# A change to a kernel

A Trainium2 kernel in raw Bass. Each change is traced through the code before it is run; then its result is given, and at the end why.

## The kernel

This version passes the check below. Parts that the changes do not touch are left out, as marked.

~~~python
import numpy as np
import concourse.bass as bass
from concourse import mybir
F32 = mybir.dt.float32
BF16 = mybir.dt.bfloat16
F16 = mybir.dt.float16
I32 = mybir.dt.int32
ALU = mybir.AluOpType
ACT = mybir.ActivationFunctionType
AX = mybir.AxisListType.X
P = 128
D = 128
J = 8
H = 2
JH = J // H
GE = P * J
W = 40
WW = 512
NT = 125
TC = 5
CN = NT * TC
QN = 8
QT = 4
QG = 4
HN = 50
CB = HN * QN
GW = QG * QN
DG = 10
HP = 10
NP_ = HN // HP
ROUND = 12582912.0
EPS = 1e-5
CH = (19, 8)
SQ = ((4, 15), (4,))
RT = ((6, 17), (6,))
def program(nc, x, src, dst, ea, eps, We, be, W1, b1, bn_g, bn_b, bn_rm, bn_rv, W2, b2, ln_g, ln_b,
            Wm, Wself, out):
    N = x.shape[0]
    E = src.shape[0]
    G = -(-E // GE)
    PAIRS = G // 2
    assert G == 2 * PAIRS and N % (2 * CN) == 0
    DUP = G * GE - E
    CPAIRS = N // (2 * CN)
    NW = -(-N // WW)
    NPAD = NW * WW
    assert NPAD >= N + W
    KT = E // P
    KREM = E - KT * P
    KC = -(-(KT + 1) // P)
    KPAD = KC * P
    KFULL = KT // P
    NQ = QG * G
    DC = 10
    assert HN * NT == N and DC * CN == N and DC * 2 * DG * GW >= N and NQ * QN >= N and KREM > 0
    x2_dram = nc.dram_tensor("x2_rows", (N, D), F32, kind="Internal").ap()
    counts = nc.dram_tensor("counts", (G, P, HN * GW), F16, kind="Internal").ap()
    from contextlib import ExitStack
    ctx = ExitStack()
    with ctx:
        def sb(name, shape, dt=F32):
            return ctx.enter_context(nc.sbuf_tensor(name, shape, dt))
        def ps(name, shape):
            return ctx.enter_context(nc.psum_tensor(name, shape, F32))
        def sem(name):
            return ctx.enter_context(nc.semaphore(name))
        acc = sb("acc", [P, NPAD])
        iota = sb("iota", [P, NPAD])
# ... lines 69 to 85 left out
        be3 = sb("be3", [3, D], BF16)
        ones3 = sb("ones3", [3, P], BF16)
        reg = sb("reg", [P, 5760])
        Rh = [reg[:, n * 800:(n + 1) * 800].bitcast(BF16).rearrange("p (t c) -> p t c", t=QT) for n in range(2)]
        cbuf = [reg[:, 1600 + b * 800:2400 + b * 800].bitcast(F16).rearrange("p (t n) -> p t n", t=HN)
                for b in range(2)]
        Lh = [reg[:, 3200 + n * 256:3456 + n * 256].bitcast(BF16).rearrange("p (t c) -> p t c", t=QT)
              for n in range(2)]
        ea_sb = [reg[:, 3712 + b * 1024:4736 + b * 1024].rearrange("p (j d) -> p j d", j=J) for b in range(2)]
        z = reg[0:NT, 0:2560].rearrange("p (s t d) -> p s t d", s=4, t=TC)
        rest = reg[0:NT, 2560:3840].rearrange("p (s t d) -> p s t d", s=2, t=TC)
        hT = reg[:, 3840:4465].rearrange("p (t n) -> p t n", t=TC)
        aT = reg[:, 4480:5105].rearrange("p (t n) -> p t n", t=TC)
        srci = [sb(f"srci{b}", [P, J], I32) for b in range(2)]
        dsti = [sb(f"dsti{b}", [P, J], I32) for b in range(2)]
        xg = [sb(f"xg{b}", [P, J, D]) for b in range(2)]
        mix = sb("mix", [P, 9600])
        parts = mix[0:NT, :].bitcast(BF16).rearrange("p (s t d) -> p s t d", s=3, t=HN)
        lo_all = mix[:, 0:KPAD]
        kk_all = mix[:, KPAD:2 * KPAD]
        bq_all = mix[:, 2 * KPAD:3 * KPAD]
        at = 3 * KPAD
        eaT = [mix[:, at + h * 512:at + h * 512 + 512].rearrange("p (j e) -> p j e", j=JH) for h in range(H)]
        at += 1024
        pre = [mix[:, at + h * 512:at + h * 512 + 512].rearrange("p (j e) -> p j e", j=JH) for h in range(H)]
        at += 1024
        msg = [mix[:, at + h * 512:at + h * 512 + 512].rearrange("p (j e) -> p j e", j=JH) for h in range(H)]
        assert at + 1024 <= 9600
        big = sb("big", [P, 12800])
        drow = big[:, 0:KPAD]
        srow = big[:, KPAD:2 * KPAD]
        drow_i, srow_i = drow.bitcast(I32), srow.bitcast(I32)
        drow_f = big[:, 2 * KPAD:3 * KPAD]
        srow_f = big[:, 3 * KPAD:4 * KPAD]
        iota8 = big[:, 4 * KPAD:4 * KPAD + NQ]
        below = big[:, 4 * KPAD + NQ:4 * KPAD + NQ + KC * NQ // 2].bitcast(BF16).rearrange("p (c q) -> p c q", c=KC)
        assert 4 * KPAD + NQ + KC * NQ // 2 <= 12800
        piece = [big[:, k * 1600:(k + 1) * 1600].bitcast(F16).rearrange("p (g t n) -> p g t n", g=DG, t=HP)
                 for k in range(NP_)]
        whot = big[:, 0:J * WW].rearrange("p (j w) -> p j w", j=J)
        ones_col = sb("ones_col", [P, 1], BF16)
        starts = sb("starts", [1, NQ], I32)
        starts_f = sb("starts_f", [1, NQ])
        tab = sb("tab", [P, CB], F16)
        tab0 = sb("tab0", [P, P], F16)
        key = [sb(f"key{n}", [P, 2, QT]) for n in range(2)]
        found = sb("found", [P, QT])
        fcol = sb("fcol", [P, 2])
        rel = sb("rel", [P, J])
        relm = sb("relm", [P, 2, J])
# ... lines 136 to 150 left out
        psC2 = ps("psC", [P, 8, D])
        psN = psC2
        psC = [psC2[:, 4 * n:4 * n + 4, :].rearrange("p a b -> p (a b)")[:, 0:CB] for n in range(2)]
        psS = [psM2[0:1, 4 * n:4 * n + 4, :].rearrange("p a b -> p (a b)")[:, 0:NQ // 2] for n in range(2)]
        s_const = sem("s_const")
        s_ioc = sem("s_ioc")
# ... lines 157 to 170 left out
        s_rel = sem("s_rel")
        s_hot = sem("s_hot")
        s_seg = sem("s_seg")
        s_acc = sem("s_acc")
# ... lines 175 to 194 left out
        e_nm = sem("e_nm")
        e_bl = sem("e_bl")
        e_cnt = sem("e_cnt")
        e_st = sem("e_st")
        c_key = sem("c_key")
        c_hot = sem("c_hot")
        c_mm = sem("c_mm")
# ... lines 202 to 219 left out
        s_through = sem("s_through")
        s_acc0 = sem("s_acc0")
# ... lines 222 to 227 left out
        block = ctx.enter_context(nc.Block())
        def later(value):
            return not isinstance(value, int) or value > 0
        def edges(t, off):
            return t[bass.ds(off, GE)].rearrange("(p j) -> p j", j=J)
        def attrs(off):
            return ea[bass.ds(off, GE), :].rearrange("(p j) d -> p (j d)", j=J)
        def group_offset(i, b, last):
            return E - GE if last and b == 1 else i * (2 * GE) + b * GE
        def node_rows(t, c):
            return t[bass.ds(c * CN, CN), :].rearrange("(t p) d -> p t d", p=NT)
        SMALL = 3 + 2 + 6 + 3 + 1
        @block.sync
        def _(sp):
            sp.wait_ge(e_clr, 2)
            cut = KFULL * P * P
            for rows_i, t in ((drow_i, dst), (srow_i, src)):
                sp.dma_start(rows_i[:, 0:KFULL * P].rearrange("p (c e) -> p c e", c=KFULL),
                             t[0:cut].rearrange("(c p e) -> p c e", p=P, e=P)).then_inc(e_row, 16)
                sp.dma_start(rows_i[0:KT - KFULL * P, KFULL * P:KPAD],
                             t[cut:KT * P].rearrange("(p e) -> p e", e=P)).then_inc(e_row, 16)
                sp.dma_start(rows_i[KT - KFULL * P:KT - KFULL * P + 1, KFULL * P:KFULL * P + KREM],
                             t[KT * P:E].rearrange("(o e) -> o e", o=1)).then_inc(e_row, 16)
            for k, w in enumerate((We, W1, W2)):
                sp.dma_start(wrow[:, k, :], w).then_inc(s_const, 16)
            sp.dma_start(Wm_sb[:, :], Wm).then_inc(s_const, 16)
            sp.dma_start(Ws_sb[:, :], Wself).then_inc(s_const, 16)
            for k, v in enumerate((b1, bn_g, bn_b, bn_rm, bn_rv)):
                sp.dma_start(cols[:, k:k + 1], v.rearrange("(p o) -> p o", o=1)).then_inc(s_const, 16)
            sp.dma_start(cols[:, 5:6], eps.rearrange("(a o) -> a o", o=1).broadcast_to([P, 1])).then_inc(s_const, 16)
            for k, v in enumerate((b2, ln_g, ln_b)):
                sp.dma_start(rows[:, k, :], v.rearrange("(o d) -> o d", o=1).broadcast_to([P, D])).then_inc(s_const, 16)
            sp.dma_start(be_row[:, 0, :], be.rearrange("(o d) -> o d", o=1)).then_inc(s_const, 16)
            sp.wait_ge(s_prep, 5)
            for k in range(3):
                sp.dma_start(be3[k:k + 1, :], be_part[0:1, k, :]).then_inc(s_be, 16)
            def load(i, b, last):
                off = group_offset(i, b, last)
                if later(16 * J * i):
                    sp.wait_ge(s_xg[b], 16 * J * i)
                sp.sem_inc(s_through, 1)
                if later(2 * i + b - 1):
                    sp.wait_ge(s_acc, 2 * i + b - 1)
                sp.dma_start(srci[b][:, :], edges(src, off)).then_inc(s_ix[b], 16)
                sp.dma_start(dsti[b][:, :], edges(dst, off)).then_inc(s_ea[b], 16)
                if later(H * i):
                    sp.wait_ge(s_tr[b], H * i)
                sp.dma_start(ea_sb[b][:, :, :].rearrange("p j d -> p (j d)"), attrs(off)).then_inc(s_ea[b], 16)
# ... lines 276 to 282 left out
            def general_loads(l, sp_off, g):
                if later(g * NW):
                    sp.wait_ge(g_acc[l], g * NW)
                sp.dma_start(srci[0][:, :], edges(src, sp_off)).then_inc(g_in[l], 16)
                sp.dma_start(dsti[0][:, :], edges(dst, sp_off)).then_inc(g_in[l], 16)
                if l == 0:
                    sp.dma_start(ea_sb[0][:, :, :].rearrange("p j d -> p (j d)"), attrs(sp_off)).then_inc(g_in[l], 16)
            def general(l):
                sp.wait_ge((s_flag, s_flag2)[l], 1)
                v = sp.value_load((flag, flag2)[l][0:1, 0:1], min_val=0, max_val=1)
                with sp.If(v == 1):
                    general_loads(l, 0, 0)
                    with sp.Fori(1, G - 1) as g:
                        general_loads(l, g * GE, g)
                    general_loads(l, E - GE, G - 1)
# ... lines 298 to 300 left out
                def step(i):
                    for b in range(2):
                        c = i * 2 + b
                        if later(16 * i):
                            sp.wait_ge(n_out[l][b], 16 * i)
                        sp.dma_start(xc[b][:, :, :], node_rows(source, c)).then_inc(n_x[l][b], 16)
                    for b in range(2):
                        c = i * 2 + b
                        sp.wait_ge(n_ch[l], c * CH[l] + CH[l])
                        sp.dma_start(node_rows(target, c), oc[b][:, :, :]).then_inc(n_out[l][b], 16)
# ... lines 311 to 318 left out
            def dense_loads(c):
                for h in range(2):
                    for k in range(NP_):
                        if later(c * (2 * NP_) + (h * NP_ + k - NP_ + 1)):
                            sp.wait_ge(p_us, c * (2 * NP_) + (h * NP_ + k - NP_ + 1))
                        sp.dma_start(piece[k][:, :, :, :],
                                     counts[bass.ds(c * (2 * DG) + h * DG, DG), :, k * HP * GW:(k + 1) * HP * GW]
                                     .rearrange("g p (t n) -> p g t n", t=HP)).then_inc(p_ld[k], 16)
# ... lines 327 to 333 left out
        def _(pool):
# ... lines 335 to 337 left out
            pool.memset(ones_col[:, :], 1.0).then_inc(s_ioc, 1)
            pool.wait_ge(s_ioc, 4)
            pool.affine_select(out=ident[:, :], in_=ident[:, :], compare_op=ALU.not_equal, fill=1.0, base=0,
                               pattern=[[-1, P]], channel_multiplier=1).then_inc(s_ioc, 1)
            pool.affine_select(out=keep[:, :], in_=keep[:, :], compare_op=ALU.is_ge, fill=0.0, base=-DUP,
                               pattern=[[1, J]], channel_multiplier=J).then_inc(s_ioc, 1)
            pool.iota(iota[:, :], [[1, NPAD]], base=0, channel_multiplier=0,
                      allow_small_or_imprecise_dtypes=True).then_inc(s_ioc, 1)
            pool.iota(iota8, [[QN, NQ]], base=0, channel_multiplier=0,
                      allow_small_or_imprecise_dtypes=True).then_inc(s_ioc, 1)
            pool.iota(tab[:, :], [[1, CB]], base=1, channel_multiplier=0,
                      allow_small_or_imprecise_dtypes=True).then_inc(s_ioc, 1)
            pool.iota(tab0[:, :], [[1, P]], base=0, channel_multiplier=0,
                      allow_small_or_imprecise_dtypes=True).then_inc(s_ioc, 1)
            def gather(table, idx, rows_, signal):
                pool.sem_inc(s_through, 1)
                for j in range(J):
                    pool.indirect_dma_start(rows_[:, j, :], None, table,
                                            bass.IndirectOffsetOnAxis(ap=idx[:, j:j + 1], axis=0)).then_inc(signal, 16)
            def group(i, b):
                pool.wait_ge(s_ix[b], 16 * i + 16)
                if later(H * i):
                    pool.wait_ge(s_pre[b], H * i)
                gather(x[:, :], srci[b], xg[b], s_xg[b])
# ... lines 362 to 366 left out
            def general(l, table):
                pool.wait_ge((s_flag, s_flag2)[l], 1)
                v = pool.value_load((flag, flag2)[l][0:1, 0:1], min_val=0, max_val=1)
                with pool.If(v == 1):
                    def group(g):
                        pool.wait_ge(g_in[l], g * (48 - 16 * l) + (48 - 16 * l))
                        if later(g * NW):
                            pool.wait_ge(g_acc[l], g * NW)
                        gather(table, srci[0], xg[0], g_xg[l])
                    group(0)
                    with pool.Fori(1, G) as g:
                        group(g)
# ... lines 379 to 402 left out
        def _(act):
            act.wait_ge(s_prep, 7)
            nc.scalar.activation(bn_t[:, 1:2], bn_t[:, 0:1], ACT.Sqrt).then_inc(s_bn, 1)
            for n_, (out_, ps_) in enumerate(((srow[:, 0:J * P], psT2[:, :, :]),
                                              (srow[:, J * P:KPAD], psC2[:, 0:KC - J, :]),
                                              (drow[:, 0:J * P], psM2[:, :, :]),
                                              (drow[:, J * P:KPAD], psT2[:, 0:KC - J, :]))):
                act.wait_ge(e_tr, n_ + 1)
                nc.scalar.copy(out_.rearrange("p (c e) -> p c e", e=P), ps_).then_inc(e_cp, 1)
            def group(i, b):
                g = i * 2 + b
                for h in range(H):
                    act.wait_ge(s_tr[b], H * i + h + 1)
                    if later(4 * i + 2 * b):
                        act.wait_ge(s_mm, 4 * i + 2 * b)
                    nc.scalar.copy(eaT[h][:, :, :], psT[h][:, :, :]).then_inc(s_eaT, 1)
                if later(16 * i):
                    act.wait_ge(c_st[b], 16 * i)
                for q in range(QG):
                    act.wait_ge(c_mm, g * QG + (q + 1))
                    nc.scalar.copy(cbuf[b][:, :, q * QN:(q + 1) * QN],
                                   psC[q % 2].rearrange("p (t n) -> p t n", t=HN)).then_inc(c_ev, 1)
                for h in range(H):
                    act.wait_ge(s_pre[b], H * i + h + 1)
                    if later(2 * i + b):
                        act.wait_ge(s_seg, 2 * i + b)
                    nc.scalar.activation(msg[h][:, :, :], pre[h][:, :, :], ACT.Relu).then_inc(s_msg, 1)
                act.wait_ge(c_ev, g * QG + QG)
                act.dma_start(counts[bass.ds(g, 1), :, :].rearrange("g p f -> (g p) f"),
                              cbuf[b][:, :, :].rearrange("p t n -> p (t n)")).then_inc(c_st[b], 16)
# ... lines 433 to 440 left out
                def general_group(g):
                    for h in range(H):
                        act.wait_ge(g_tr, g * H + (h + 1))
                        if later(g * H):
                            act.wait_ge(g_mm, g * H)
                        nc.scalar.copy(eaT[h][:, :, :], psT[h][:, :, :]).then_inc(g_eaT, 1)
                    for h in range(H):
                        act.wait_ge(g_pre, g * H + (h + 1))
                        if later(g * NW):
                            act.wait_ge(g_seg[0], g * NW)
                        nc.scalar.activation(msg[h][:, :, :], pre[h][:, :, :], ACT.Relu).then_inc(g_msg, 1)
# ... lines 452 to 454 left out
            def step(c):
                act.wait_ge(n_h1, c + 1)
                if later(c):
                    act.wait_ge(n_h2[0], c)
                nc.scalar.activation(aT[:, :, :], psT_node, ACT.Relu, bias=bn_bias[:, :],
                                     scale=bn_scale[:, :]).then_inc(n_a1, 1)
                for k in range(2):
                    act.wait_ge(n_ch[0], c * CH[0] + SQ[0][k])
                    nc.scalar.activation(z[:, 1, :, :], z[:, 0, :, :], ACT.Square).then_inc(n_sq[0], 1)
                    act.wait_ge(n_ch[0], c * CH[0] + RT[0][k])
                    nc.scalar.activation(st[:, 4, :], st[:, 3, :], ACT.Sqrt).then_inc(n_sq[0], 1)
# ... lines 466 to 468 left out
            def dense(c):
                for h in range(2):
                    act.wait_ge(p_us, c * (2 * NP_) + NP_ * (h + 1))
                    nc.scalar.copy(acc[:, bass.ds(c * (2 * DG * GW) + h * DG * GW, DG * GW)],
                                   psA[h][:, 0:DG * GW]).then_inc(p_ev, 1)
# ... lines 474 to 476 left out
            def step(c):
                act.wait_ge(n_xT[1], c + 1)
                if later(c):
                    act.wait_ge(n_h2[1], c)
                nc.scalar.copy(aT[:, :, :], psN_node).then_inc(n_aT, 1)
                act.wait_ge(n_ch[1], c * CH[1] + SQ[1][0])
                nc.scalar.activation(z[:, 1, :, :], z[:, 0, :, :], ACT.Square).then_inc(n_sq[1], 1)
                act.wait_ge(n_ch[1], c * CH[1] + RT[1][0])
                nc.scalar.activation(st[:, 4, :], st[:, 3, :], ACT.Sqrt).then_inc(n_sq[1], 1)
# ... lines 486 to 489 left out
        def _(dve):
            nc.vector.memset(drow_i, -1).then_inc(e_clr, 1)
            nc.vector.memset(srow_i, -1).then_inc(e_clr, 1)
            nc.vector.memset(acc[:, :], 0.0).then_inc(s_acc0, 1)
            nc.vector.memset(found[:, :], 0.0).then_inc(s_acc0, 1)
            nc.vector.memset(vmax[:, :], 0.0).then_inc(s_acc0, 1)
            nc.vector.memset(vmin[:, :], 0.0).then_inc(s_acc0, 1)
            dve.wait_ge(s_const, 16 * SMALL)
            n = [0]
            def prep(ins):
                n[0] += 1
                ins.then_inc(s_prep, 1)
                dve.wait_ge(s_prep, n[0])
# ... lines 503 to 513 left out
            prep(nc.vector.scalar_tensor_tensor(out=bn_bias[:, :], in0=bn_t[:, 3:4], scalar=bn_scale[:, :],
                                                in1=cols[:, 2:3], op0=ALU.mult, op1=ALU.add))
            dve.wait_ge(s_ioc, 10)
            prep(nc.vector.tensor_scalar(keep1[:, :], keep[:, :], -1.0, None, ALU.add))
            dve.wait_ge(s_wT, 1)
            for k, t in enumerate((WeT, W1T, W2T)):
                nc.vector.tensor_copy(t[:, :], psT[0][:, k, :]).then_inc(s_ready, 1)
            dve.wait_ge(s_acc0, 4)
            dve.wait_ge(e_row, 96)
            nc.vector.tensor_copy(srow_f, srow_i).then_inc(e_f, 1)
            nc.vector.tensor_copy(drow_f, drow_i).then_inc(e_f, 1)
            dve.wait_ge(e_f, 2)
            dve.wait_ge(s_ioc, 10)
            for c in range(KC):
                nc.vector.tensor_scalar(below[:, c, :], iota8, drow_f[:, c * P:c * P + 1], None,
                                        ALU.is_gt).then_inc(e_bl, 1)
            m = [0]
            def number(ins):
                m[0] += 1
                ins.then_inc(e_nm, 1)
                dve.wait_ge(e_nm, m[0])
            dve.wait_ge(e_cp, 2)
            number(nc.vector.tensor_scalar(lo_all, srow, 1.0 / NT, 0.5 / NT - 0.5, ALU.mult, ALU.add))
            number(nc.vector.tensor_scalar(kk_all, lo_all, ROUND, None, ALU.add))
            number(nc.vector.tensor_scalar(kk_all, kk_all, -ROUND, None, ALU.add))
            number(nc.vector.scalar_tensor_tensor(out=lo_all, in0=kk_all, scalar=-float(NT), in1=srow,
                                                  op0=ALU.mult, op1=ALU.add))
            dve.wait_ge(e_cp, 4)
            number(nc.vector.tensor_scalar(srow, drow, 1.0 / QN, 0.5 / QN - 0.5, ALU.mult, ALU.add))
            number(nc.vector.tensor_scalar(srow, srow, ROUND, None, ALU.add))
            number(nc.vector.tensor_scalar(bq_all, srow, -ROUND, None, ALU.add))
            number(nc.vector.scalar_tensor_tensor(out=drow, in0=bq_all, scalar=-float(QN), in1=drow,
                                                  op0=ALU.mult, op1=ALU.add))
            number(nc.vector.scalar_tensor_tensor(out=kk_all, in0=kk_all, scalar=float(QN), in1=drow,
                                                  op0=ALU.mult, op1=ALU.add))
            number(nc.vector.tensor_scalar(kk_all, kk_all, 1.0, None, ALU.add))
            dve.wait_ge(e_cnt, 1)
            for n_ in range(2):
                nc.vector.tensor_scalar(starts_f[:, n_ * (NQ // 2):(n_ + 1) * (NQ // 2)], psS[n_],
                                        -float(KPAD - KT), 0.0, ALU.add, ALU.max).then_inc(e_st, 1)
            dve.wait_ge(e_st, 2)
            nc.vector.tensor_scalar(starts[:, :], starts_f[:, :], float(KT + 1 - QT), None,
                                    ALU.min).then_inc(e_st, 1)
            dve.wait_ge(e_st, 3)
            def block(g, q):
                n_ = q % 2
                dve.sem_inc(s_through, 1)
                first = dve.value_load(starts[0:1, bass.ds(g * QG + q, 1)], min_val=0, max_val=KT + 1 - QT)
                if later(g * QG + (q - 1)):
                    dve.wait_ge(c_mm, g * QG + (q - 1))
                    dve.wait_ge(c_hot, g * QG + (q - 1))
                nc.vector.tensor_copy(key[n_][:, 0, :], lo_all[:, bass.ds(first, QT)]).then_inc(c_key, 1)
                nc.vector.scalar_tensor_tensor(out=key[n_][:, 1, :], in0=bq_all[:, bass.ds(first, QT)],
                                               scalar=iota[:, bass.ds(g * QG + q, 1)],
                                               in1=kk_all[:, bass.ds(first, QT)],
                                               op0=ALU.is_equal, op1=ALU.mult).then_inc(c_key, 1)
                dve.wait_ge(c_key, g * (3 * QG) + (3 * q + 2))
                nc.vector.scalar_tensor_tensor(out=found[:, :], in0=key[n_][:, 1, :], scalar=1.0, in1=found[:, :],
                                               op0=ALU.min, op1=ALU.add).then_inc(c_key, 1)
                for t in range(QT):
                    nc.vector.tensor_scalar(Lh[n_][:, t, :], tab0[:, :], key[n_][:, 0, t:t + 1], None, ALU.is_equal)
                    ins = nc.vector.tensor_scalar(Rh[n_][:, t, :], tab[:, :], key[n_][:, 1, t:t + 1], None,
                                                  ALU.is_equal)
                ins.then_inc(c_hot, 1)
                dve.wait_ge(c_key, g * (3 * QG) + (3 * q + 3))
            hot_in1 = iota[:, 0:W].unsqueeze(1).broadcast_to([P, J, W])
            def base_of(idx):
                dve.sem_inc(s_through, 1)
                return dve.value_load(idx[0:1, 0:1], min_val=0, max_val=N - 1)
            def masked(where, signal):
                nc.vector.tensor_mul(relm[:, 0, :], where, keep[:, :]).then_inc(signal, 1)
                dve.wait_ge(signal, 1)
                nc.vector.tensor_add(relm[:, 1, :], relm[:, 0, :], keep1[:, :]).then_inc(signal, 1)
                dve.wait_ge(signal, 2)
                return relm[:, 1, :]
            def add(g, b):
                base = base_of(dsti[b])
                dve.wait_ge(s_seg, g + 1)
                if later(g):
                    dve.wait_ge(s_acc, g)
                nc.vector.tensor_add(acc[:, bass.ds(base, W)], acc[:, bass.ds(base, W)],
                                     psA[0][:, 0:W]).then_inc(s_acc, 1)
            def group(i, b, last):
                g = i * 2 + b
                dve.wait_ge(s_ea[b], 32 * i + 32)
                base = base_of(dsti[b])
                if later(g):
                    dve.wait_ge(s_hot, g)
                nc.vector.tensor_scalar(rel[:, :], dsti[b][:, :], iota[:, bass.ds(base, 1)], None,
                                        ALU.subtract).then_inc(s_rel, 1)
                dve.wait_ge(s_rel, g * 3 + 1)
                nc.vector.tensor_tensor(vmax[:, :], vmax[:, :], rel[:, :], ALU.max).then_inc(s_rel, 1)
                nc.vector.tensor_tensor(vmin[:, :], vmin[:, :], rel[:, :], ALU.min).then_inc(s_rel, 1)
                dve.wait_ge(s_rel, g * 3 + 3)
                for q in range(QG):
                    block(g, q)
                    if q == 1:
                        if later(g):
                            add(g - 1, 1 - b)
                        where = masked(rel[:, :], s_mask) if last and b == 1 else rel[:, :]
                        nc.vector.tensor_tensor(hot[:, :, :], where.unsqueeze(2).broadcast_to([P, J, W]), hot_in1,
                                                ALU.is_equal).then_inc(s_hot, 1)
                dve.wait_ge(s_xg[b], 16 * J * i + 16 * J)
                if later(2 * g):
                    dve.wait_ge(s_msg, 2 * g)
                for h in range(H):
                    dve.wait_ge(s_mm, g * 2 + (h + 1))
                    nc.vector.tensor_add(pre[h][:, :, :], psM[h][:, :, :],
                                         xg[b][:, h * JH:(h + 1) * JH, :]).then_inc(s_pre[b], 1)
# ... lines 623 to 626 left out
                    group(i, b, False)
            for b in range(2):
                group(PAIRS - 1, b, True)
            add(G - 1, 1)
            k = [0]
            def chk(ins):
                k[0] += 1
                ins.then_inc(s_chk, 1)
                dve.wait_ge(s_chk, k[0])
# ... lines 636 to 670 left out
            def general(l):
                dve.wait_ge((s_flag, s_flag2)[l], 1)
                v = dve.value_load((flag, flag2)[l][0:1, 0:1], min_val=0, max_val=1)
                with dve.If(v == 1):
                    nc.vector.memset(acc[:, :], 0.0).then_inc(g_z[l], 1)
                    dve.wait_ge(g_z[l], 1)
                    general_group(l, 0, False)
                    with dve.Fori(1, G - 1) as g:
                        general_group(l, g, False)
                    general_group(l, G - 1, True)
                    dve.wait_ge(g_acc[l], G * NW)
# ... lines 682 to 686 left out
            def chain(l, c):
                k = [0]
                def link(ins):
                    k[0] += 1
                    ins.then_inc(n_ch[l], 1)
                    dve.wait_ge(n_ch[l], c * CH[l] + k[0])
                    return k[0]
                return link
            def per_row(col):
                return st[:, col, :].unsqueeze(2).broadcast_to([NT, TC, D])
# ... lines 697 to 708 left out
            def param(k):
                return rows[0:NT, k, :].unsqueeze(1).broadcast_to([NT, TC, D])
# ... lines 711 to 760 left out
        def _(pe):
# ... lines 762 to 773 left out
                    ins = nc.tensor.transpose(out_[:, c - c0, :], in_[:, c * P:(c + 1) * P], ident[:, :])
                ins.then_inc(e_tr, 1)
            pe.wait_ge(e_cp, 3)
            pe.wait_ge(e_bl, KC)
            for c in range(KC):
                for n_ in range(2):
                    ins = nc.tensor.matmul(psS[n_], ones_col[:, :], below[:, c, n_ * (NQ // 2):(n_ + 1) * (NQ // 2)],
                                           start=c == 0, stop=c == KC - 1)
            ins.then_inc(e_cnt, 1)
            pe.wait_ge(e_cp, 4)
            pe.wait_ge(e_st, 2)
            pe.wait_ge(s_be, 48)
            def block(g, q):
                pe.wait_ge(c_hot, g * QG + (q + 1))
                if later(g * QG + (q - 1)):
                    pe.wait_ge(c_ev, g * QG + (q - 1))
                for t in range(QT):
                    ins = nc.tensor.matmul(psC[q % 2], Lh[q % 2][:, t, :], Rh[q % 2][:, t, :], start=t == 0,
                                           stop=t == QT - 1)
                ins.then_inc(c_mm, 1)
            def transpose_group(b, signal):
                for h in range(H):
                    for j in range(JH):
                        ins = nc.tensor.transpose(psT[h][:, j, :], ea_sb[b][:, h * JH + j, :], ident[:, :])
                    ins.then_inc(signal, 1)
            def project(h, signal):
                nc.tensor.matmul(psM[h][:, :, :], ones3[:, :], be3[:, :].unsqueeze(1).broadcast_to([3, JH, D]),
                                 start=True, stop=False)
                for j in range(JH):
                    ins = nc.tensor.matmul(psM[h][:, j, :], eaT[h][:, j, :], WeT[:, :], start=False,
                                           stop=j == JH - 1)
                ins.then_inc(signal, 1)
            def group(i, b):
                g = i * 2 + b
                pe.wait_ge(s_ea[b], 32 * i + 32)
                if later(2 * g):
                    pe.wait_ge(s_eaT, 2 * g)
                transpose_group(b, s_tr[b])
                block(g, 0)
                if later(H * (i + b)):
                    pe.wait_ge(s_pre[1 - b], H * (i + b))
                for h in range(H):
                    pe.wait_ge(s_eaT, g * 2 + (h + 1))
                    project(h, s_mm)
                for q in range(1, QG):
                    block(g, q)
                pe.wait_ge(s_hot, g + 1)
                if later(g):
                    pe.wait_ge(s_acc, g)
                for h in range(H):
                    pe.wait_ge(s_msg, g * 2 + (h + 1))
                    for j in range(JH):
                        ins = nc.tensor.matmul(psA[0][:, 0:W], msg[h][:, j, :], hot[:, h * JH + j, :],
                                               start=h + j == 0, stop=h * JH + j == J - 1)
                ins.then_inc(s_seg, 1)
# ... lines 829 to 840 left out
                    def group(g):
                        if l == 0:
                            pe.wait_ge(g_in[l], g * 48 + 48)
                            if later(g * H):
                                pe.wait_ge(g_eaT, g * H)
                            transpose_group(0, g_tr)
                            if later(g * H):
                                pe.wait_ge(g_pre, g * H)
                            for h in range(H):
                                pe.wait_ge(g_eaT, g * H + (h + 1))
                                project(h, g_mm)
                            pe.wait_ge(g_msg, g * H + H)
                        else:
                            pe.wait_ge(g_xg[l], g * (16 * J) + 16 * J)
                        pe.sem_inc(s_through, 1)
                        with pe.Fori(0, NW) as w:
                            pe.wait_ge(g_hot[l], g * NW + w + 1)
                            for j in range(J):
                                rows_ = msg[j // JH][:, j % JH, :] if l == 0 else xg[0][:, j, :]
                                ins = nc.tensor.matmul(psA[0][:, :], rows_, whot[:, j, :], start=j == 0,
                                                       stop=j == J - 1)
                            ins.then_inc(g_seg[l], 1)
# ... lines 863 to 928 left out
_INS = ["x", "src", "dst", "edge_attr_128", "L0_gnn_eps", "L0_gnn_We", "L0_gnn_be", "L0_gnn_W1", "L0_gnn_b1",
        "L0_gnn_bn_g", "L0_gnn_bn_b", "L0_gnn_bn_rm", "L0_gnn_bn_rv", "L0_gnn_W2", "L0_gnn_b2", "L0_gnn_ln_g",
        "L0_gnn_ln_b", "L1_gnn_W", "L1_gnn_W_self"]
def kernel(**inputs):
# ... lines 933 to 936 left out
    for name in _INS:
# ... lines 938 to 941 left out
        args.append(nc.dram_tensor(f"in_{name}", a.shape, mybir.dt.from_np(a.dtype), kind="ExternalInput").ap())
    n = inputs["x"].shape[0]
    out = nc.dram_tensor("out_rows", (n, D), F32, kind="ExternalOutput").ap()
# ... lines 945 to 948 left out
~~~

## The check

Each version is built for the chip and then run in the instruction-level simulator with its race detector on. The run must end, and the outputs must be finite and agree with the reference within bounds. A version can fail by a data race, a semaphore race, a deadlock, NaN or inf, wrong values, a read of memory that it has not written, or a refusal by the build. The simulator fills memory that was never written with NaN and refuses most reads of bytes that still belong to an earlier tile.

## Change 1, to the kernel above

~~~diff
--- before.py
+++ after.py
@@ -20,7 +20,8 @@
 TC = 5
 CN = NT * TC
 QN = 8
-QT = 4
+QT = 3
+SH = 4
 QG = 4
 HN = 50
 CB = HN * QN
@@ -51,6 +52,11 @@
     KPAD = KC * P
     KFULL = KT // P
     NQ = QG * G
+    PLANE = 3 * KPAD
+    SE = P // SH
+    UPAD = SH * KPAD - (-(-E // SE))
+    UMAX = SH * (KT + 1 - QT) + SH - 1
+    SLOTS = 14
     DC = 10
     assert HN * NT == N and DC * CN == N and DC * 2 * DG * GW >= N and NQ * QN >= N and KREM > 0
     x2_dram = nc.dram_tensor("x2_rows", (N, D), F32, kind="Internal").ap()
@@ -86,14 +92,16 @@
         be3 = sb("be3", [3, D], BF16)
         ones3 = sb("ones3", [3, P], BF16)
         reg = sb("reg", [P, 5760])
-        Rh = [reg[:, n * 800:(n + 1) * 800].bitcast(BF16).rearrange("p (t c) -> p t c", t=QT) for n in range(2)]
+        Rh = [reg[:, n * 800:n * 800 + QT * CB // 2].bitcast(BF16).rearrange("p (t c) -> p t c", t=QT)
+              for n in range(2)]
         cbuf = [reg[:, 1600 + b * 800:2400 + b * 800].bitcast(F16).rearrange("p (t n) -> p t n", t=HN)
                 for b in range(2)]
-        Lh = [reg[:, 3200 + n * 256:3456 + n * 256].bitcast(BF16).rearrange("p (t c) -> p t c", t=QT)
+        Lh = [reg[:, 3200 + n * 256:3200 + n * 256 + QT * P // 2].bitcast(BF16).rearrange("p (c t) -> p c t", t=QT)
               for n in range(2)]
         ea_sb = [reg[:, 3712 + b * 1024:4736 + b * 1024].rearrange("p (j d) -> p j d", j=J) for b in range(2)]
         z = reg[0:NT, 0:2560].rearrange("p (s t d) -> p s t d", s=4, t=TC)
         rest = reg[0:NT, 2560:3840].rearrange("p (s t d) -> p s t d", s=2, t=TC)
+        below = [reg[:, n * NQ // 2:(n + 1) * NQ // 2].bitcast(BF16) for n in range(SLOTS)]
         hT = reg[:, 3840:4465].rearrange("p (t n) -> p t n", t=TC)
         aT = reg[:, 4480:5105].rearrange("p (t n) -> p t n", t=TC)
         srci = [sb(f"srci{b}", [P, J], I32) for b in range(2)]
@@ -101,9 +109,8 @@
         xg = [sb(f"xg{b}", [P, J, D]) for b in range(2)]
         mix = sb("mix", [P, 9600])
         parts = mix[0:NT, :].bitcast(BF16).rearrange("p (s t d) -> p s t d", s=3, t=HN)
-        lo_all = mix[:, 0:KPAD]
-        kk_all = mix[:, KPAD:2 * KPAD]
-        bq_all = mix[:, 2 * KPAD:3 * KPAD]
+        lo_f = mix[:, 0:KPAD]
+        kk_f = mix[:, KPAD:2 * KPAD]
         at = 3 * KPAD
         eaT = [mix[:, at + h * 512:at + h * 512 + 512].rearrange("p (j e) -> p j e", j=JH) for h in range(H)]
         at += 1024
@@ -112,24 +119,25 @@
         msg = [mix[:, at + h * 512:at + h * 512 + 512].rearrange("p (j e) -> p j e", j=JH) for h in range(H)]
         assert at + 1024 <= 9600
         big = sb("big", [P, 12800])
-        drow = big[:, 0:KPAD]
-        srow = big[:, KPAD:2 * KPAD]
+        num = big[:, 0:SH * PLANE // 2].bitcast(F16)
+        drow, srow, drow_f, srow_f = (acc[:, k * KPAD:(k + 1) * KPAD] for k in range(4))
         drow_i, srow_i = drow.bitcast(I32), srow.bitcast(I32)
-        drow_f = big[:, 2 * KPAD:3 * KPAD]
-        srow_f = big[:, 3 * KPAD:4 * KPAD]
-        iota8 = big[:, 4 * KPAD:4 * KPAD + NQ]
-        below = big[:, 4 * KPAD + NQ:4 * KPAD + NQ + KC * NQ // 2].bitcast(BF16).rearrange("p (c q) -> p c q", c=KC)
-        assert 4 * KPAD + NQ + KC * NQ // 2 <= 12800
+        assert 4 * KPAD <= NPAD and SH * PLANE // 2 <= 12800
         piece = [big[:, k * 1600:(k + 1) * 1600].bitcast(F16).rearrange("p (g t n) -> p g t n", g=DG, t=HP)
                  for k in range(NP_)]
         whot = big[:, 0:J * WW].rearrange("p (j w) -> p j w", j=J)
         ones_col = sb("ones_col", [P, 1], BF16)
+        iota16 = sb("iota16", [P, NQ], F16)
+        fb = sb("fb", [P, KC * SH])
         starts = sb("starts", [1, NQ], I32)
-        starts_f = sb("starts_f", [1, NQ])
+        starts_f = mix[0:1, 2 * KPAD:2 * KPAD + NQ]
+        starts_k = mix[0:1, 2 * KPAD + NQ:2 * KPAD + 2 * NQ]
+        starts_s = lo_f[0:1, 0:NQ]
+        bases = sb("bases", [1, G], I32)
         tab = sb("tab", [P, CB], F16)
-        tab0 = sb("tab0", [P, P], F16)
-        key = [sb(f"key{n}", [P, 2, QT]) for n in range(2)]
-        found = sb("found", [P, QT])
+        tab0 = sb("tab0", [P, P, QT], F16)
+        key = [sb(f"key{n}", [P, QG * QT]) for n in range(2)]
+        found = sb("found", [P, QG * QT])
         fcol = sb("fcol", [P, 2])
         rel = sb("rel", [P, J])
         relm = sb("relm", [P, 2, J])
@@ -195,6 +203,8 @@
         e_nm = sem("e_nm")
         e_bl = sem("e_bl")
         e_cnt = sem("e_cnt")
+        e_rot = sem("e_rot")
+        e_bs = sem("e_bs")
         e_st = sem("e_st")
         c_key = sem("c_key")
         c_hot = sem("c_hot")
@@ -248,6 +258,9 @@
                              t[cut:KT * P].rearrange("(p e) -> p e", e=P)).then_inc(e_row, 16)
                 sp.dma_start(rows_i[KT - KFULL * P:KT - KFULL * P + 1, KFULL * P:KFULL * P + KREM],
                              t[KT * P:E].rearrange("(o e) -> o e", o=1)).then_inc(e_row, 16)
+            sp.dma_start(bases[0:1, 0:G - 1], dst[0:(G - 1) * GE].rearrange("(g e) -> g e", e=GE)[:, 0:1]
+                         .rearrange("g o -> o g")).then_inc(e_bs, 16)
+            sp.dma_start(bases[0:1, G - 1:G], dst[E - GE:E - GE + 1].rearrange("(o e) -> o e", o=1)).then_inc(e_bs, 16)
             for k, w in enumerate((We, W1, W2)):
                 sp.dma_start(wrow[:, k, :], w).then_inc(s_const, 16)
             sp.dma_start(Wm_sb[:, :], Wm).then_inc(s_const, 16)
@@ -265,10 +278,9 @@
                 off = group_offset(i, b, last)
                 if later(16 * J * i):
                     sp.wait_ge(s_xg[b], 16 * J * i)
-                sp.sem_inc(s_through, 1)
-                if later(2 * i + b - 1):
-                    sp.wait_ge(s_acc, 2 * i + b - 1)
                 sp.dma_start(srci[b][:, :], edges(src, off)).then_inc(s_ix[b], 16)
+                if later(6 * i + 3 * b - 3):
+                    sp.wait_ge(s_rel, 6 * i + (3 * b - 3))
                 sp.dma_start(dsti[b][:, :], edges(dst, off)).then_inc(s_ea[b], 16)
                 if later(H * i):
                     sp.wait_ge(s_tr[b], H * i)
@@ -343,11 +355,11 @@
                                pattern=[[1, J]], channel_multiplier=J).then_inc(s_ioc, 1)
             pool.iota(iota[:, :], [[1, NPAD]], base=0, channel_multiplier=0,
                       allow_small_or_imprecise_dtypes=True).then_inc(s_ioc, 1)
-            pool.iota(iota8, [[QN, NQ]], base=0, channel_multiplier=0,
+            pool.iota(iota16[:, :], [[1, NQ]], base=0, channel_multiplier=0,
                       allow_small_or_imprecise_dtypes=True).then_inc(s_ioc, 1)
             pool.iota(tab[:, :], [[1, CB]], base=1, channel_multiplier=0,
                       allow_small_or_imprecise_dtypes=True).then_inc(s_ioc, 1)
-            pool.iota(tab0[:, :], [[1, P]], base=0, channel_multiplier=0,
+            pool.iota(tab0[:, :, :], [[1, P], [0, QT]], base=0, channel_multiplier=0,
                       allow_small_or_imprecise_dtypes=True).then_inc(s_ioc, 1)
             def gather(table, idx, rows_, signal):
                 pool.sem_inc(s_through, 1)
@@ -409,6 +421,12 @@
                                               (drow[:, J * P:KPAD], psT2[:, 0:KC - J, :]))):
                 act.wait_ge(e_tr, n_ + 1)
                 nc.scalar.copy(out_.rearrange("p (c e) -> p c e", e=P), ps_).then_inc(e_cp, 1)
+            act.wait_ge(e_nm, 14)
+            for sh in range(1, SH):
+                k = sh * SE
+                act.dma_start(num[0:P - k, sh * PLANE:(sh + 1) * PLANE], num[k:P, 0:PLANE]).then_inc(e_rot, 16)
+                act.dma_start(num[P - k:P, sh * PLANE:(sh + 1) * PLANE].rearrange("p (a k) -> p a k", a=3)[:, :, 0:KPAD - 1],
+                              num[0:k, 0:PLANE].rearrange("p (a k) -> p a k", a=3)[:, :, 1:KPAD]).then_inc(e_rot, 16)
             def group(i, b):
                 g = i * 2 + b
                 for h in range(H):
@@ -490,7 +508,6 @@
         def _(dve):
             nc.vector.memset(drow_i, -1).then_inc(e_clr, 1)
             nc.vector.memset(srow_i, -1).then_inc(e_clr, 1)
-            nc.vector.memset(acc[:, :], 0.0).then_inc(s_acc0, 1)
             nc.vector.memset(found[:, :], 0.0).then_inc(s_acc0, 1)
             nc.vector.memset(vmax[:, :], 0.0).then_inc(s_acc0, 1)
             nc.vector.memset(vmin[:, :], 0.0).then_inc(s_acc0, 1)
@@ -518,76 +535,101 @@
             dve.wait_ge(s_wT, 1)
             for k, t in enumerate((WeT, W1T, W2T)):
                 nc.vector.tensor_copy(t[:, :], psT[0][:, k, :]).then_inc(s_ready, 1)
-            dve.wait_ge(s_acc0, 4)
             dve.wait_ge(e_row, 96)
             nc.vector.tensor_copy(srow_f, srow_i).then_inc(e_f, 1)
             nc.vector.tensor_copy(drow_f, drow_i).then_inc(e_f, 1)
             dve.wait_ge(e_f, 2)
-            dve.wait_ge(s_ioc, 10)
-            for c in range(KC):
-                nc.vector.tensor_scalar(below[:, c, :], iota8, drow_f[:, c * P:c * P + 1], None,
-                                        ALU.is_gt).then_inc(e_bl, 1)
             m = [0]
             def number(ins):
                 m[0] += 1
                 ins.then_inc(e_nm, 1)
                 dve.wait_ge(e_nm, m[0])
+            number(nc.vector.tensor_scalar(fb[:, :], drow_f.rearrange("p (u e) -> p u e", e=SE)[:, :, 0],
+                                           1.0 / QN, 0.5 / QN - 0.5, ALU.mult, ALU.add))
+            number(nc.vector.tensor_scalar(fb[:, :], fb[:, :], ROUND, None, ALU.add))
+            number(nc.vector.tensor_scalar(fb[:, :], fb[:, :], -ROUND, None, ALU.add))
+            dve.wait_ge(s_ioc, 10)
+            for n_ in range(KC * SH):
+                if n_ >= SLOTS:
+                    dve.wait_ge(e_cnt, n_ - SLOTS + 1)
+                nc.vector.tensor_scalar(below[n_ % SLOTS], iota16[:, :], fb[:, n_:n_ + 1], None,
+                                        ALU.is_gt).then_inc(e_bl, 1)
+            numv = num[:, 0:PLANE]
             dve.wait_ge(e_cp, 2)
-            number(nc.vector.tensor_scalar(lo_all, srow, 1.0 / NT, 0.5 / NT - 0.5, ALU.mult, ALU.add))
-            number(nc.vector.tensor_scalar(kk_all, lo_all, ROUND, None, ALU.add))
-            number(nc.vector.tensor_scalar(kk_all, kk_all, -ROUND, None, ALU.add))
-            number(nc.vector.scalar_tensor_tensor(out=lo_all, in0=kk_all, scalar=-float(NT), in1=srow,
+            number(nc.vector.tensor_scalar(lo_f, srow, 1.0 / NT, 0.5 / NT - 0.5, ALU.mult, ALU.add))
+            number(nc.vector.tensor_scalar(kk_f, lo_f, ROUND, None, ALU.add))
+            number(nc.vector.tensor_scalar(kk_f, kk_f, -ROUND, None, ALU.add))
+            number(nc.vector.scalar_tensor_tensor(out=numv[:, 0:KPAD], in0=kk_f, scalar=-float(NT), in1=srow,
                                                   op0=ALU.mult, op1=ALU.add))
             dve.wait_ge(e_cp, 4)
             number(nc.vector.tensor_scalar(srow, drow, 1.0 / QN, 0.5 / QN - 0.5, ALU.mult, ALU.add))
             number(nc.vector.tensor_scalar(srow, srow, ROUND, None, ALU.add))
-            number(nc.vector.tensor_scalar(bq_all, srow, -ROUND, None, ALU.add))
-            number(nc.vector.scalar_tensor_tensor(out=drow, in0=bq_all, scalar=-float(QN), in1=drow,
+            number(nc.vector.tensor_scalar(srow, srow, -ROUND, None, ALU.add))
+            number(nc.vector.tensor_copy(numv[:, 2 * KPAD:3 * KPAD], srow))
+            number(nc.vector.scalar_tensor_tensor(out=drow, in0=srow, scalar=-float(QN), in1=drow,
                                                   op0=ALU.mult, op1=ALU.add))
-            number(nc.vector.scalar_tensor_tensor(out=kk_all, in0=kk_all, scalar=float(QN), in1=drow,
+            number(nc.vector.scalar_tensor_tensor(out=kk_f, in0=kk_f, scalar=float(QN), in1=drow,
                                                   op0=ALU.mult, op1=ALU.add))
-            number(nc.vector.tensor_scalar(kk_all, kk_all, 1.0, None, ALU.add))
-            dve.wait_ge(e_cnt, 1)
+            number(nc.vector.tensor_scalar(numv[:, KPAD:2 * KPAD], kk_f, 1.0, None, ALU.add))
+            nc.vector.memset(acc[:, :], 0.0).then_inc(s_acc0, 1)
+            dve.wait_ge(e_cnt, KC * SH)
             for n_ in range(2):
                 nc.vector.tensor_scalar(starts_f[:, n_ * (NQ // 2):(n_ + 1) * (NQ // 2)], psS[n_],
-                                        -float(KPAD - KT), 0.0, ALU.add, ALU.max).then_inc(e_st, 1)
+                                        -float(UPAD + 1), 0.0, ALU.add, ALU.max).then_inc(e_st, 1)
             dve.wait_ge(e_st, 2)
-            nc.vector.tensor_scalar(starts[:, :], starts_f[:, :], float(KT + 1 - QT), None,
-                                    ALU.min).then_inc(e_st, 1)
-            dve.wait_ge(e_st, 3)
-            def block(g, q):
+            w_ = [2]
+            def start(ins):
+                w_[0] += 1
+                ins.then_inc(e_st, 1)
+                dve.wait_ge(e_st, w_[0])
+            start(nc.vector.tensor_scalar(starts_f, starts_f, float(UMAX), None, ALU.min))
+            start(nc.vector.tensor_scalar(starts_k, starts_f, 1.0 / SH, 0.5 / SH - 0.5, ALU.mult, ALU.add))
+            start(nc.vector.tensor_scalar(starts_k, starts_k, ROUND, None, ALU.add))
+            start(nc.vector.tensor_scalar(starts_k, starts_k, -ROUND, None, ALU.add))
+            start(nc.vector.scalar_tensor_tensor(out=starts_s, in0=starts_k, scalar=-float(SH), in1=starts_f,
+                                                 op0=ALU.mult, op1=ALU.add))
+            start(nc.vector.scalar_tensor_tensor(out=starts[:, :], in0=starts_s, scalar=float(PLANE), in1=starts_k,
+                                                 op0=ALU.mult, op1=ALU.add))
+            dve.wait_ge(e_rot, 16 * 2 * (SH - 1))
+            dve.wait_ge(e_bs, 32)
+            dve.wait_ge(s_acc0, 4)
+            def keys(g, b):
+                dve.sem_inc(s_through, 1)
+                first = [dve.value_load(starts[0:1, bass.ds(g * QG + q, 1)], min_val=0,
+                                        max_val=(SH - 1) * PLANE + KT + 1 - QT) for q in range(QG)]
+                for q in range(QG):
+                    ins = nc.vector.scalar_tensor_tensor(
+                        out=key[b][:, q * QT:(q + 1) * QT], in0=num[:, bass.ds(first[q] + 2 * KPAD, QT)],
+                        scalar=iota[:, bass.ds(g * QG + q, 1)], in1=num[:, bass.ds(first[q] + KPAD, QT)],
+                        op0=ALU.is_equal, op1=ALU.mult)
+                ins.then_inc(c_key, 1)
+                dve.wait_ge(c_key, g * 2 + 1)
+                nc.vector.scalar_tensor_tensor(out=found[:, :], in0=key[b][:, :], scalar=1.0, in1=found[:, :],
+                                               op0=ALU.min, op1=ALU.add).then_inc(c_key, 1)
+                return first
+            def block(g, b, q, first):
                 n_ = q % 2
-                dve.sem_inc(s_through, 1)
-                first = dve.value_load(starts[0:1, bass.ds(g * QG + q, 1)], min_val=0, max_val=KT + 1 - QT)
                 if later(g * QG + (q - 1)):
                     dve.wait_ge(c_mm, g * QG + (q - 1))
-                    dve.wait_ge(c_hot, g * QG + (q - 1))
-                nc.vector.tensor_copy(key[n_][:, 0, :], lo_all[:, bass.ds(first, QT)]).then_inc(c_key, 1)
-                nc.vector.scalar_tensor_tensor(out=key[n_][:, 1, :], in0=bq_all[:, bass.ds(first, QT)],
-                                               scalar=iota[:, bass.ds(g * QG + q, 1)],
-                                               in1=kk_all[:, bass.ds(first, QT)],
-                                               op0=ALU.is_equal, op1=ALU.mult).then_inc(c_key, 1)
-                dve.wait_ge(c_key, g * (3 * QG) + (3 * q + 2))
-                nc.vector.scalar_tensor_tensor(out=found[:, :], in0=key[n_][:, 1, :], scalar=1.0, in1=found[:, :],
-                                               op0=ALU.min, op1=ALU.add).then_inc(c_key, 1)
+                nc.vector.tensor_tensor(Lh[n_], tab0[:, :, :],
+                                        num[:, bass.ds(first[q], QT)].unsqueeze(1).broadcast_to([P, P, QT]),
+                                        ALU.is_equal)
                 for t in range(QT):
-                    nc.vector.tensor_scalar(Lh[n_][:, t, :], tab0[:, :], key[n_][:, 0, t:t + 1], None, ALU.is_equal)
-                    ins = nc.vector.tensor_scalar(Rh[n_][:, t, :], tab[:, :], key[n_][:, 1, t:t + 1], None,
-                                                  ALU.is_equal)
+                    ins = nc.vector.tensor_scalar(Rh[n_][:, t, :], tab[:, :], key[b][:, q * QT + t:q * QT + t + 1],
+                                                  None, ALU.is_equal)
                 ins.then_inc(c_hot, 1)
-                dve.wait_ge(c_key, g * (3 * QG) + (3 * q + 3))
             hot_in1 = iota[:, 0:W].unsqueeze(1).broadcast_to([P, J, W])
-            def base_of(idx):
+            def base_of(g):
                 dve.sem_inc(s_through, 1)
-                return dve.value_load(idx[0:1, 0:1], min_val=0, max_val=N - 1)
+                return dve.value_load(bases[0:1, bass.ds(g, 1)], min_val=0, max_val=N - 1)
             def masked(where, signal):
                 nc.vector.tensor_mul(relm[:, 0, :], where, keep[:, :]).then_inc(signal, 1)
                 dve.wait_ge(signal, 1)
                 nc.vector.tensor_add(relm[:, 1, :], relm[:, 0, :], keep1[:, :]).then_inc(signal, 1)
                 dve.wait_ge(signal, 2)
                 return relm[:, 1, :]
-            def add(g, b):
-                base = base_of(dsti[b])
+            def add(g):
+                base = base_of(g)
                 dve.wait_ge(s_seg, g + 1)
                 if later(g):
                     dve.wait_ge(s_acc, g)
@@ -596,7 +638,7 @@
             def group(i, b, last):
                 g = i * 2 + b
                 dve.wait_ge(s_ea[b], 32 * i + 32)
-                base = base_of(dsti[b])
+                base = base_of(g)
                 if later(g):
                     dve.wait_ge(s_hot, g)
                 nc.vector.tensor_scalar(rel[:, :], dsti[b][:, :], iota[:, bass.ds(base, 1)], None,
@@ -605,11 +647,12 @@
                 nc.vector.tensor_tensor(vmax[:, :], vmax[:, :], rel[:, :], ALU.max).then_inc(s_rel, 1)
                 nc.vector.tensor_tensor(vmin[:, :], vmin[:, :], rel[:, :], ALU.min).then_inc(s_rel, 1)
                 dve.wait_ge(s_rel, g * 3 + 3)
+                first = keys(g, b)
                 for q in range(QG):
-                    block(g, q)
+                    block(g, b, q, first)
                     if q == 1:
                         if later(g):
-                            add(g - 1, 1 - b)
+                            add(g - 1)
                         where = masked(rel[:, :], s_mask) if last and b == 1 else rel[:, :]
                         nc.vector.tensor_tensor(hot[:, :, :], where.unsqueeze(2).broadcast_to([P, J, W]), hot_in1,
                                                 ALU.is_equal).then_inc(s_hot, 1)
@@ -627,7 +670,7 @@
                     group(i, b, False)
             for b in range(2):
                 group(PAIRS - 1, b, True)
-            add(G - 1, 1)
+            add(G - 1)
             k = [0]
             def chk(ins):
                 k[0] += 1
@@ -774,12 +817,12 @@
                     ins = nc.tensor.transpose(out_[:, c - c0, :], in_[:, c * P:(c + 1) * P], ident[:, :])
                 ins.then_inc(e_tr, 1)
             pe.wait_ge(e_cp, 3)
-            pe.wait_ge(e_bl, KC)
-            for c in range(KC):
+            for c in range(KC * SH):
+                pe.wait_ge(e_bl, c + 1)
                 for n_ in range(2):
-                    ins = nc.tensor.matmul(psS[n_], ones_col[:, :], below[:, c, n_ * (NQ // 2):(n_ + 1) * (NQ // 2)],
-                                           start=c == 0, stop=c == KC - 1)
-            ins.then_inc(e_cnt, 1)
+                    ins = nc.tensor.matmul(psS[n_], ones_col[:, :], below[c % SLOTS][:, n_ * (NQ // 2):(n_ + 1) * (NQ // 2)],
+                                           start=c == 0, stop=c == KC * SH - 1)
+                ins.then_inc(e_cnt, 1)
             pe.wait_ge(e_cp, 4)
             pe.wait_ge(e_st, 2)
             pe.wait_ge(s_be, 48)
@@ -788,7 +831,7 @@
                 if later(g * QG + (q - 1)):
                     pe.wait_ge(c_ev, g * QG + (q - 1))
                 for t in range(QT):
-                    ins = nc.tensor.matmul(psC[q % 2], Lh[q % 2][:, t, :], Rh[q % 2][:, t, :], start=t == 0,
+                    ins = nc.tensor.matmul(psC[q % 2], Lh[q % 2][:, :, t], Rh[q % 2][:, t, :], start=t == 0,
                                            stop=t == QT - 1)
                 ins.then_inc(c_mm, 1)
             def transpose_group(b, signal):
~~~

### Trace

**Step 1. The hunks, in order.**
- Constants: `QT` goes 4 to 3. `SH = 4`, `PLANE`, `SE`, `UPAD`, `UMAX` and `SLOTS = 14` are new.
- Buffers in `reg`: `Rh` and `Lh` are narrowed and `Lh` is interleaved. `below` becomes 14 slots inside `reg`.
- Buffers in `mix` and `big`: `lo_f` and `kk_f` stay in `mix`. `num` (fp16) fills `big[:, 0:SH * PLANE // 2]`.
- Buffers in `acc`: the four row tensors move into `acc`.
- Small tensors: `iota16`, `fb` and `bases` are new; `starts_f`, `starts_k` and `starts_s` lie in `mix`; `tab0`, `key` and `found` are resized.
- Semaphores: `e_rot` and `e_bs` are new.
- SP: two DMAs fill `bases`. In `load`, the `s_acc` wait becomes an `s_rel` wait placed after the `srci` load.
- Pool: the iotas change for `iota16` and `tab0`.
- ACT: six rotation DMAs follow `e_nm` 14.
- DVE: `acc` is cleared later. `fb`, sliding `below`, `num`, starts, `keys`, `block` and `base_of` are new or changed.
- PE: the count loop runs `KC * SH` trips and increments `e_cnt` each trip; `Lh` is read with a stride.

**Step 2. Sizes.** `HN * NT` gives N = 6250. E is not printed. The constants fit E = 200000 (an assumption): G = 196, NQ = 784, KT = 1562, KREM = 64, KC = 13 and KPAD = 1664. NW is 13, so NPAD = 6656, and `4 * KPAD` is also 6656, so the assert holds exactly. `SH * PLANE // 2` is 9984, under 12800. Named SBUF tensors grow by 1568 (`iota16`) + 208 (`fb`) + 784 (`bases`) + 512 (`tab0`) + 32 (`key`) + 32 (`found`) = 3136 bytes. The removed `starts_f` frees 784 * 4 = 3136 bytes. Net growth is zero.

**Step 3. Is `Rh`/`Lh` in range?** `Rh` needs 3 * 400 / 2 = 600 words of its 800. `Lh` needs 3 * 128 / 2 = 192 of its 256. Both fit.

**Step 4. What does `below` overlap?** Slot n is `reg[:, n * NQ // 2:(n + 1) * NQ // 2]`, that is words 392n to 392n + 392.
- Slot 9 covers 3528 to 3920.
- Slot 10 covers 3920 to 4312.
- Slot 11 covers 4312 to 4704.
- Slot 12 covers 4704 to 5096.
- Slot 13 covers 5096 to 5488, inside the 5760 words of `reg`.

`ea_sb[0]` is words 3712 to 4736 and `ea_sb[1]` is 4736 to 5760. Slots 9 to 13 therefore lie on both edge-attribute buffers. With another G near this one, the offsets barely move. `NQ * QN >= N` forces NQ to be at least 782, so the overlap does not depend on the assumed E.

**Step 5. Is the first `ea_sb` load ordered with `below`?** On SP, the program waits for `s_prep` 5, issues three `be3` DMAs, and comes to `load`. For i = 0, b = 0:
- `later(16 * J * i)` is false.
- `later(6 * i + 3 * b - 3)` tests -3, false.
- `later(H * i)` is false.

The DMA into `ea_sb[0]` is then issued with no wait. For b = 1 the tests are 0, 0 and 0, so `ea_sb[1]` is the same. The calls to `load` are in a left-out stretch. The diff does not touch it, and before the change `below` lived in `big`, so nothing there had to wait for the counting.

**Step 6. When does DVE write those slots?** DVE finishes the preparation, waits for `s_ioc`, `s_wT`, `e_row` 96 and `e_f`, then computes `fb` through `e_nm` 3. Trips `n_` 0 to 13 write slots 0 to 13 with no `e_cnt` wait, because `if n_ >= SLOTS` is false. Trip 14 waits for `e_cnt` 1, and the last trip, 51, waits for `e_cnt` 38 and writes slot 9. None of these waits mentions `s_ea`. Can `s_prep` order the pair? It only shows that DVE passed its fifth preparation step, which precedes the `below` writes. Can `e_row` order it? Those DMAs were issued earlier on SP, and their completion says nothing about a later DMA.

**Step 7. Does a reader close it?** PE reads `below[c % SLOTS]` after `e_bl`, also without `s_ea`. The wait on `s_ea[b]` comes in PE's `group`, after the whole count. It protects the transpose from an unfinished load, but not from DVE having overwritten the loaded bytes. The accesses stay unordered: a DMA write of `ea_sb[0]` against DVE writes and PE reads of slots 9 to 12, and likewise `ea_sb[1]` against slots 12 and 13. If the DMA lands first, edge attributes become 0/1 bf16 patterns. If it lands in between, counts read fp32 attributes.

**Step 8. The other reused bytes.** `acc` is cleared after the last `number`, which waits `e_nm` 14. `e_cp` 4 covers the ACT copies and, through `e_tr`, the transposes. The clear is ordered. `starts_f` starts at word `2 * KPAD` of `mix`, where `bq_all` was, and `starts_s` takes `lo_f` after its last read. Both hold. `Rh` and `Lh` are written after DVE waits for `e_cnt` 52, so the low slots are finished.

**Step 9. Rotation.** The `number` calls are 3 + 4 + 7 = 14, matching ACT's `e_nm` 14. Six DMAs give 96, matching `16 * 2 * (SH - 1)`. The unwritten last column, 1663, is never read: the highest read column is 1560 + 2 = 1562. The largest `num` index end is 14976 + 1560 + 3328 + 3 = 19867, under 19968.

**Step 10. Starts.** UPAD = 6656 - 6250 = 406. Padding of -1 gives `fb` = -1 and always counts, so subtracting 407 gives the unit containing the boundary. Block numbers up to 783 and keys up to 400 are exact in fp16. The window is 384 edges, against about 256 in a block of eight nodes. How the data is drawn is not printed, and the `found` test lies in left-out lines.

**Step 11. Moved waits.** The `s_rel` value 3(g - 2) + 3 equals `6 * i + 3 * b - 3`, so `dsti` is free by then. The base now comes from `bases`, waited by `e_bs` 32, which justifies dropping the `s_acc` wait. In `keys`, `c_key` reaches `g * 2 + 1` before `found` is updated; the preceding group's two increments are included. The removed `c_hot` wait is covered by `c_mm`, which PE raises only after `c_hot`.

**Step 12. Operands.** The strided `Lh` is a legal stationary pattern over one partition dimension. The fp16 and bf16 operands of DVE are all in SBUF. `psS` halves are 392 fp32 columns, each in its own 2 KiB bank. No build refusal appears in the printed lines.

**Step 13. Weighing.** The arithmetic, counts and capacities hold. The fault is the placement of `below` slots 9 to 13 on `ea_sb`, whose first loads SP issues with no wait on the counting. The missing order exists on every schedule, and the race detector should meet it in the prologue before any output is compared. Corrupted edge attributes would be the later symptom. The forecast is a data race.

Verdict before the run: it fails with a data race (chance of passing: 4 in 100).

### Result

The version was refused by the build.

~~~text
ValueError: Your last dimension for in_dst ap.ap=[[1024, 201]] isn't contiguous! This results in O(n) DMAs for 1 element each. Fix or silence with `dma_start(..., allow_slow_non_contiguous=True)` or `with nc.allow_non_contiguous_dma(reason=...)`, which add [1, 1] padding
  line 988, in kernel: program(nc, *args, out)
  line 250, in program: @block.sync
  line 261, in _: sp.dma_start(bases[0:1, 0:G - 1], dst[0:(G - 1) * GE].rearrange("(g e) -> g e", e=GE)[:, 0:1]
~~~

## Trying a fix

The message rejects a DMA side `[[1024, 201]]`: the last dimension steps `GE` = 1024 elements. It belongs to the new `bases` load, where `dst[...][:, 0:1]`, rearranged `g o -> o g`, leaves `G - 1` = 201 single elements, so G is 202. A repair needs adjacent elements in the last dimension and must keep `bases` packed. Two per group can land in the free tail of `big` behind `num`; DVE then keeps the first of each. No other printed load has that stride; the rotations end in contiguous columns. The build stopped before the separate fault of steps 4 to 7 could run: with NQ = 808, `below` slots 9 to 13 are words 3636 to 5656, on `ea_sb`. The left-out calls of `load` likely add no wait, so SP must wait for the count.

~~~diff
--- before.py
+++ after.py
@@ -135,4 +135,5 @@
         starts_s = lo_f[0:1, 0:NQ]
         bases = sb("bases", [1, G], I32)
+        base2 = big[0:1, SH * PLANE // 2:SH * PLANE // 2 + 2 * G].bitcast(I32).rearrange("p (g e) -> p g e", e=2)
         tab = sb("tab", [P, CB], F16)
         tab0 = sb("tab0", [P, P, QT], F16)
@@ -259,7 +260,7 @@
                 sp.dma_start(rows_i[KT - KFULL * P:KT - KFULL * P + 1, KFULL * P:KFULL * P + KREM],
                              t[KT * P:E].rearrange("(o e) -> o e", o=1)).then_inc(e_row, 16)
-            sp.dma_start(bases[0:1, 0:G - 1], dst[0:(G - 1) * GE].rearrange("(g e) -> g e", e=GE)[:, 0:1]
-                         .rearrange("g o -> o g")).then_inc(e_bs, 16)
-            sp.dma_start(bases[0:1, G - 1:G], dst[E - GE:E - GE + 1].rearrange("(o e) -> o e", o=1)).then_inc(e_bs, 16)
+            sp.dma_start(base2[0:1, 0:G - 1, :],
+                         dst[0:(G - 1) * GE].rearrange("(o g e) -> o g e", o=1, e=GE)[:, :, 0:2]).then_inc(e_bs, 16)
+            sp.dma_start(base2[0:1, G - 1, :], dst[E - GE:E - GE + 2].rearrange("(o e) -> o e", o=1)).then_inc(e_bs, 16)
             for k, w in enumerate((We, W1, W2)):
                 sp.dma_start(wrow[:, k, :], w).then_inc(s_const, 16)
@@ -275,4 +276,5 @@
             for k in range(3):
                 sp.dma_start(be3[k:k + 1, :], be_part[0:1, k, :]).then_inc(s_be, 16)
+            sp.wait_ge(e_cnt, KC * SH)
             def load(i, b, last):
                 off = group_offset(i, b, last)
@@ -593,4 +595,5 @@
             dve.wait_ge(e_rot, 16 * 2 * (SH - 1))
             dve.wait_ge(e_bs, 32)
+            start(nc.vector.tensor_copy(bases[:, :], base2[:, :, 0]))
             dve.wait_ge(s_acc0, 4)
             def keys(g, b):
~~~

Both sides of the load now end in two adjacent elements. The staging ends at word 9984 + 404 = 10388 of 12800, and no tensor is added. `start` waits for the copy before any `value_load` of `bases`. The count needs only DMAs issued before the new SP wait, so no cycle appears, and `e_cnt` 52 covers every slot write and read. Left-out users of `big`, the SBUF total and faults the build hid remain; passing is somewhat likelier than not. Chance of passing: 66 in 100.

The patched version passed the check.

The run confirms the patched version as a whole, in the simulator and not on a chip. It cures the refusal: both sides now end in two adjacent int32. The try said that a repair needs adjacent elements; that was too strict, since the message also offers an opt-in. No run tested the `e_cnt` wait alone, and its need rests on a guess that the left-out calls of `load` add none. Placed before `load`, it also holds back the `srci` and `dsti` loads, although only `ea_sb` shares those bytes.

## Why change 1 failed

The rule comes from the message: in raw Bass, as here, the builder refuses a DMA whose last dimension is not contiguous unless the caller opts in. `.rearrange("g o -> o g")` puts g last, and the pattern in the message has only the pair `[1024, 201]`. The builder stops while it traces `@block.sync`, before any instruction is simulated.

Before the change no such load existed. `base_of` read `idx[0:1, 0:1]` of `dsti[b]`, which `edges` fills from one contiguous run of `GE` elements.

The DMA page of the Trainium skill says that a strided last dimension lowers to one descriptor per element. That describes a cost, and one descriptor for each group is far below its limit of 65,535 per engine.

On a chip. The build refuses this version, so no program exists and nothing reaches a chip.

The trace in hindsight. No step examined `sp.dma_start(bases[0:1, 0:G - 1], ...`. Step 11 used only its semaphore, `e_bs` 32, and step 12 wrote "No build refusal appears" after looking at DVE, PE and `psS` operands. The slice and the swap of dimensions were printed, so the stride could be read there.

Step 2 assumed E = 200000, but G is 202. `below` slots are 404 words: slot 11 lies on both `ea_sb` buffers and slot 12 on `ea_sb[1]` alone. The named tensors grow by 3208 bytes against 3232 freed, so net growth is -24 bytes, not zero. The `psS` halves are 404 columns. With `KREM > 0`, E lies between 205825 and 206847, so `UPAD` is 192 to 223 and not 406, and the amount subtracted is `UPAD + 1` and not 407. The highest read column is KT, 1608 to 1615, the largest `num` index end is at most 19920, and block numbers go up to 807. The bounds those steps drew, column 1663 unread, index end under 19968 and block numbers exact in fp16, still hold.

The race of steps 4 to 7, which the verdict named, was never run by itself. The overlap with `ea_sb` from word 3712 survives the recount, and no printed wait of the failing version orders it. The patched version keeps the 14 slots and orders them with `sp.wait_ge(e_cnt, KC * SH)`. Its pass shows that the order suffices, not that the race would have been reported.

To carry over. When a change adds a DMA that picks one element per row or swaps dimensions, write out the last [step, count] pair on both sides. If, in raw Bass, the step is more than 1 and the call does not opt in, expect a refusal by the build and settle that before tracing any race.
